# A change to a kernel

A Trainium2 kernel in raw Bass. Each change is traced through the code before it is run; then its result is given, and at the end why.

## The inputs

From the reference program:

~~~python
kernel_name = 'mk_gps_d1_gnn_r8_78e2d6'
~~~

The reference program's inputs, by name, type and shape:

~~~text
x: float32 [2500, 256]
src: int32 [42500]
dst: int32 [42500]
L0_gnn_W0: float32 [512, 256]
L0_gnn_b0: float32 [256]
L0_gnn_W1: float32 [512, 256]
L0_gnn_b1: float32 [256]
L0_gnn_W2: float32 [512, 256]
L0_gnn_b2: float32 [256]
L0_gnn_Wf: float32 [1024, 256]
L0_gnn_bf: float32 [256]
L0_mix_w_qkv: float32 [256, 768]
L0_mix_b_qkv: float32 [768]
L0_mix_kln_g: float32 [32]
L0_mix_kln_b: float32 [32]
L0_mix_vln_g: float32 [32]
L0_mix_vln_b: float32 [32]
L0_mix_w1: float32 [256, 256]
L0_mix_b1: float32 [256]
L0_mix_w2: float32 [256, 256]
L0_mix_b2: float32 [256]
L0_ffn_Wr: float32 [256, 8]
L0_ffn_br: float32 [8]
L0_ffn_ln_g: float32 [8, 256]
L0_ffn_ln_b: float32 [8, 256]
L0_ffn_W1: float32 [8, 256, 1024]
L0_ffn_b1: float32 [8, 1024]
L0_ffn_W2: float32 [8, 1024, 256]
L0_ffn_b2: float32 [8, 256]
~~~

## The kernel

This version passes the check below. Parts that the changes do not touch are left out, as marked.

~~~python
import contextlib
import numpy as np
import concourse.bass as bass
from concourse import mybir
ALU = mybir.AluOpType
ACT = mybir.ActivationFunctionType
AX_X = mybir.AxisListType.X
F32, F16 = mybir.dt.float32, mybir.dt.float16
I32, U32 = mybir.dt.int32, mybir.dt.uint32
P = 128
N = 2500
D = 256
KD = D // P
NT = (N + P - 1) // P
NP = NT * P
LAST = N - (NT - 1) * P
NC = NP // 512
E_ALL = 42500
NOWHERE = 4095
GW = 16
NG = NP // GW
GB = NG // 2
STEP = 16
WIN = 3 * P
NWIN = 2688
NS = NWIN // P
EC = (E_ALL + P - 1) // P
KEYS = NT * GW
PASSES = (E_ALL + WIN - 1) // WIN
GC = 512 // GW
SETS = 4
HEADS = 8
HC = D // HEADS
NE = 8
H = 1024
KH = H // P
TOPK = 2
NB = (TOPK * N + NE * (P - 1)) // P
SLOTS = NB * P
EPS = 1e-5
WS = 64.0
AT_B = NT * NP * 2
HALF = KD * NP * 2
def split_memory(mem):
    def view(off, dims, dt):
        size = 4 if dt in (F32, I32, U32) else 2
        n = int(np.prod(dims))
        v = mem[:, off // 2:(off + n * size) // 2]
        if dt != F16:
            v = v.bitcast(dt)
        if len(dims) == 2:
            v = v.rearrange("p (a b) -> p a b", b=dims[1])
        elif len(dims) == 3:
            v = v.rearrange("p (a b c) -> p a b c", b=dims[1], c=dims[2])
        elif len(dims) == 4:
            v = v.rearrange("p (a b c d) -> p a b c d", b=dims[1], c=dims[2], d=dims[3])
        return v
    return view
def build(nc, I, out):
    ctx = contextlib.ExitStack()
    with ctx:
        ctx.enter_context(nc.allow_non_contiguous_dma(reason="small parameter rows"))
        TOP = 211968
        mem = ctx.enter_context(nc.sbuf_tensor("mem", [P, TOP // 2], F16))
        view = split_memory(mem)
        ps = ctx.enter_context(nc.psum_tensor("ps", [P, 8, 512], F32))
        names = {}
        def S(name):
            if name not in names:
                names[name] = ctx.enter_context(nc.semaphore(name))
            return names[name]
        xslots = nc.dram_tensor("xslots", (SLOTS, D), F32).ap()
        yslots = nc.dram_tensor("yslots", (SLOTS, D), F32).ap()
        off = 0
        at = view(0, [NC * NT, 512], F16)
        ht_hi = view(AT_B, [KD, NP], F16)
# ... lines 77 to 82 left out
        ACC_B = AT_B + 4 * HALF
        acc = view(ACC_B, [NT, D], F32)
        WR_B = ACC_B + NT * D * 4
# ... lines 86 to 95 left out
        RC_B = WR_B + 24576
# ... lines 97 to 105 left out
        C_B = RC_B + 15360
# ... lines 107 to 109 left out
        ident = view(C_B, [P], F32)
# ... lines 111 to 114 left out
        mv = view(C_B + 2112, [NT, 2], F32)
        rstd = view(C_B + 2304, [NT], F32)
# ... lines 117 to 122 left out
        eps = view(C_B + 2464, [1], F32)
# ... lines 124 to 134 left out
        nmr = view(C_B + 2560, [NT], F32)
        std = view(C_B + 2640, [NT], F32)
        R_B = C_B + 2720 + 768
# ... lines 138 to 140 left out
        def temp(dims, dt):
            v = view(spot[0], dims, dt)
            spot[0] += -(-int(np.prod(dims)) * (2 if dt == F16 else 4) // 32) * 32
            assert spot[0] <= end[0]
            return v
        CHUNK = NT * 512 * 2
# ... lines 147 to 151 left out
        wkvc = temp([KD, 512], F32)
# ... lines 153 to 181 left out
        sk = temp([KD], F32)
        kst = temp([4, 16], F32)
        kst2 = temp([4, 16], F32)
        zero = temp([D], F32)
        ka, kb, kc, klo = (view(i * 3072, [2, WIN], F32) for i in range(4))
        ki = view(4 * 3072, [2, WIN], I32)
        st6 = view(R_B, [NT, 6], F32)
        EW = 16384
        w_e = [[view(EW * e, [KD, H], F16), view(EW * e + 4096, [KD, H], F16),
                view(EW * e + 8192, [KH, D], F16), view(EW * e + 12288, [KH, D], F16)] for e in range(NE)]
        W1_HI, W1_LO, W2_HI, W2_LO = (i * 2048 for i in range(4))
        EWN = EW // 2
        b2_all = view(NE * EW, [NE, D], F32)
        ew_raw = [view(8192 * i + 12288, [2048], F32) for i in range(2 * NE)]
        assert 8192 * (2 * NE - 1) + 12288 + 8192 <= ACC_B
        RAW_IN_AT = (AT_B - 12288) // 8192
        rt = [RC_B]
        def small(dims, dt=F32):
            v = view(rt[0], dims, dt)
            rt[0] += -(-int(np.prod(dims)) * 4 // 32) * 32
            return v
        logit, mx = small([NT, NE]), small([NT, NE])
        hot1, hot2, hot12 = small([NT, NE]), small([NT, NE]), small([NT, NE])
        top = small([NT, NE], U32)
        assert rt[0] <= RC_B + 12288
        rt[0] = R_B
        tot_a, tot_b, rank = small([NT, NE]), small([NT, NE]), small([NT, NE])
        topf = small([NT, 2])
        slot_f, slot = small([TOPK, NT]), small([TOPK, NT], U32)
        wgt = small([TOPK, NT])
        nblk, cum, cum2, base = small([NE]), small([NE]), small([NE]), small([NE])
        nblk_i = small([NE], I32)
        valid = small([1])
        blk = small([NB])
        blk_e = small([NB], I32)
        assert rt[0] <= TOP, rt[0]
        wr, br = view(R_B + 4096, [KD, NE], F32), view(R_B + 4096 + 64, [NE], F32)
        blk_ge = view(RC_B + 12288, [NB, NE], F32)
        xn2 = view(WR_B, [NT, D], F32)
        yT = view(RC_B + 12288, [2, KD, P], F32)
        xe = view(WR_B, [KD, P], F32)
        xe_hi, xe_lo = view(WR_B + 1024, [2, KD, P], F16), view(WR_B + 2048, [2, KD, P], F16)
        hf = view(WR_B + 3072, [2, KH, P], F32)
        h_hi, h_lo = view(WR_B + 11264, [2, KH, P], F16), view(WR_B + 15360, [2, KH, P], F16)
        x_in, y_out = view(WR_B + 19456, [2, D], F32), view(WR_B + 21504, [2, D], F32)
        w1_now = view(WR_B + 23552, [2, 2, KD, H], F16)
        assert WR_B + 23552 + 16384 <= C_B
        y1, y2 = view(0, [NT, D], F32), view(NT * D * 4, [NT, D], F32)
        PHASES1 = 3
        NPAIR = NB // 2
        BIAS_DMAS = 8
        X_PARTS = ((0, 6), (6, 13), (13, NT - 1))
        DEG_BANK = (0, 1, 4, 2, 3)
        X_BANK = (2, 3, 6, 7)
        G_BATCH, G_FOLD, G_H1, G_OUT = (8, 4, 4), (8, 4, 4), 4, 4
        OUT_BANK = (2, 3, 5)
# ... lines 238 to 242 left out
        BANK = (2, 3, 0, 1)
        def barrier(e):
            NBAR_i[e] = NBAR_i.get(e, 0) + 1
            e.drain().then_inc(S("phase"), 1)
            e.wait_ge(S("phase"), 5 * NBAR_i[e])
        NBAR_i = {}
        def unsorted(e):
            return e.value_load(bad[0:1, 0:1], min_val=0, max_val=1 << 20)
        block = ctx.enter_context(nc.Block())
        HALF_LIST = [(wd_hi[:, l], wd_lo[:, l], stg[:, l, 0:2]) for l in range(3)]
        HALF_LIST += [(wbf_hi[:, l, :, w], wbf_lo[:, l, :, w], stg[:, l, 2 + 2 * w:4 + 2 * w]) for l in range(3) for w in range(2)]
        HALF_LIST += [(wf3_hi, wf3_lo, stg3), (w2_hi, w2_lo, stgw2), (wkv_hi, wkv_lo, wkvc)]
        NSPLIT = len(HALF_LIST)
        def heads(v, first, n=8):
            return v.rearrange("p (h c) -> p h c", c=HC)
        def bc(v, dims):
            return v.to_broadcast(dims)
        @block.sync
        def _(sp):
            x = I["x"]
            sp.dma_start(samp_i, I["dsamp"]).then_inc(S("samp_in"), 16)
            sp.dma_start(pair, I["dpair"]).then_inc(S("pair_in"), 16)
            for q, (t0, t1) in enumerate(X_PARTS):
                sp.dma_start(acc[:, t0:t1, :], x[t0 * P:t1 * P, :].rearrange("(t p) d -> p t d", p=P)).then_inc(S(f"x_in{q}"), 16)
            sp.wait_ge(S("pad0"), 1)
            sp.dma_start(acc[0:LAST, NT - 1, :], x[(NT - 1) * P:N, :]).then_inc(S(f"x_in{len(X_PARTS) - 1}"), 16)
            sp.dma_start(wqkv, I["L0_mix_w_qkv"].rearrange("(r p) d -> p r d", p=P)).then_inc(S("wqkv_in"), 16)
            sp.dma_start(w1, I["L0_mix_w1"].rearrange("(r p) d -> p r d", p=P)).then_inc(S("w1_in"), 16)
            for l in range(3):
                sp.dma_start(stg[:, l, 0:4, :], I[f"L0_gnn_W{l}"].rearrange("(r p) d -> p r d", p=P)).then_inc(S("w_in"), 16)
                sp.dma_start(stg[:, l, 4:6, :], I["L0_gnn_Wf"][l * D:(l + 1) * D, :].rearrange("(r p) d -> p r d", p=P)).then_inc(S("w_in"), 16)
            sp.dma_start(stg3, I["L0_gnn_Wf"][3 * D:4 * D, :].rearrange("(r p) d -> p r d", p=P)).then_inc(S("w_in"), 16)
            sp.dma_start(stgw2, I["L0_mix_w2"].rearrange("(r p) d -> p r d", p=P)).then_inc(S("w_in"), 16)
            sp.wait_ge(S("consts"), 1)
            sp.wait_ge(S("wkvc"), 1)
            sp.dma_start(xslots.rearrange("(b p) d -> p b d", p=P), zero.rearrange("p (b d) -> p b d", b=1).to_broadcast([P, NB, D])).then_inc(S("slots_zero"), 16)
            sp.wait_ge(S("slots_zero"), 16)
            barrier(sp)
            with sp.If(unsorted(sp) > 0):
                with sp.Fori(0, PASSES) as q:
                    sp.wait_ge(S("any_read"), q + 1)
                    for tab, dst in ((I["srcw"], any_s), (I["dstw"], any_d)):
                        sp.dma_start(dst[0:GB], tab[bass.ds(q * (WIN // STEP), 1), :].to_broadcast([GB, WIN])).then_inc(S("any_in"), 16)
            sp.nop()
            barrier(sp)
            sp.dma_start(wr, I["L0_ffn_Wr"].rearrange("(k p) e -> p k e", p=P)).then_inc(S("wr_in"), 16)
            sp.dma_start(br, I["L0_ffn_br"].partition_broadcast(P)).then_inc(S("wr_in"), 16)
            sp.wait_ge(S("agg"), 3 * NC)
            for i in range(2 * NE):
                e, w = divmod(i, 2)
                if i == RAW_IN_AT:
                    sp.wait_ge(S("f3"), NT)
                src = (I["L0_ffn_W1"], I["L0_ffn_W2"])[w][e].rearrange("(k p) n -> p k n", p=P)
                sp.dma_start(ew_raw[i].rearrange("p (k n) -> p k n", k=(KD, KH)[w]), src).then_inc(S(f"ew_in{e}"), 16)
            barrier(sp)
            sp.wait_ge(S("ew_lo"), 2 * NE)
            sp.dma_start(b2_all, I["L0_ffn_b2"].rearrange("e d -> (e d)").partition_broadcast(P)).then_inc(S("b2_in"), 16)
            barrier(sp)
            def load(b, u):
                sp.wait_ge(S("e_turned"), b + 1)
                sp.dma_start(x_in[:, u], xslots[bass.ds(b * P, P), :]).then_inc(S(f"e_x{u}"), 16)
            load(0, 0)
            load(1, 1)
            with sp.Fori(0, NPAIR - 1) as bb:
                for u in range(2):
                    load(2 * bb + 2 + u, u)
            load(NB - 1, 0)
            barrier(sp)
            for t in range(NT):
                n = P if t < NT - 1 else LAST
                sp.wait_ge(S("final"), t + 1)
                sp.dma_start(out[t * P:t * P + n, :], acc[0:n, t, :]).then_inc(S("out"), 16)
            sp.wait_ge(S("out"), 16 * NT)
        @block.gpsimd
        def _(pool):
            pool.memset(ident, 0.0)
# ... lines 319 to 322 left out
            pool.memset(kv_n[:, :, D + P:D + P + 1], 1.0)
            pool.memset(kv_n[:, :, D + 2 * P + 1:D + 2 * P + 2], 1.0)
            pool.memset(blockdiag, 1.0 / N)
            pool.memset(zero, 0.0)
            pool.memset(stack, 0.0)
            pool.memset(eps, EPS).then_inc(S("fill"), 1)
            pool.iota(bounds, [[GW, NG + 2]], base=0, channel_multiplier=0, allow_small_or_imprecise_dtypes=True)
# ... lines 330 to 353 left out
            pool.tensor_tensor(acc, acc, xn, ALU.add).then_inc(S("acc"), 1)
            pool.wait_ge(S("bias_in"), 16 * BIAS_DMAS)
            pool.tensor_tensor(bout[:, 0], bout[:, 0], bout[:, 1], ALU.add).then_inc(S("acc"), 1)
            pool.wait_ge(S("acc"), 2)
            pool.tensor_tensor(acc, acc, bout[:, 0:1, :].to_broadcast([P, NT, D]), ALU.add).then_inc(S("acc"), 1)
# ... lines 359 to 375 left out
                        pool.tensor_tensor(tmp_p[:, f], tmp_p[:, f], has[:, c * 512:(c + 1) * 512], ALU.mult).then_inc(S("own_has"), 1)
            barrier(pool)
            pool.iota(blk, [[1, NB]], base=0, channel_multiplier=0, allow_small_or_imprecise_dtypes=True)
            pool.iota(valid, [[0, 1]], base=0, channel_multiplier=1, allow_small_or_imprecise_dtypes=True).then_inc(S("blk"), 1)
            pool.wait_ge(S("slots"), 1)
            pool.wait_ge(S("slots_zero"), 16)
            for t in range(NT):
                n = P if t < NT - 1 else LAST
                pool.wait_ge(S("xn2"), t + 1)
                for q in range(TOPK):
                    pool.indirect_dma_start(out=xslots, out_offset=bass.IndirectOffsetOnAxis(ap=slot[0:n, q, t:t + 1], axis=0),
                                            in_=xn2[0:n, t, :], in_offset=None).then_inc(S("scattered"), 16)
            pool.wait_ge(S("scattered"), 16 * NT * TOPK)
            barrier(pool)
            def store(b, u):
                pool.wait_ge(S("e_out"), b + 3)
                pool.dma_start(yslots[bass.ds(b * P, P), :], y_out[:, u]).then_inc(S(f"e_y{u}"), 16)
            with pool.Fori(0, NPAIR) as bb:
                for u in range(2):
                    store(2 * bb + u, u)
            store(NB - 1, 0)
            pool.wait_ge(S("e_y0"), 16 * (NPAIR + 1))
            pool.wait_ge(S("e_y1"), 16 * NPAIR)
            barrier(pool)
            for t in range(NT):
                n = P if t < NT - 1 else LAST
                for q, y_ in enumerate((y1, y2)):
                    pool.indirect_dma_start(out=y_[0:n, t, :], out_offset=None, in_=yslots,
                                            in_offset=bass.IndirectOffsetOnAxis(ap=slot[0:n, q, t:t + 1], axis=0)).then_inc(S(f"y_in{t // 2}"), 16)
        @block.vector
        def _(v):
            steps = [0]
            def step(ins):
                steps[0] += 1
                ins.then_inc(S("v_step"), 1)
                v.wait_ge(S("v_step"), steps[0])
# ... lines 412 to 646 left out
                    ins = v.bn_aggr(mv[:, t - 2, :], st6[:, t - 2, :])
            ins.then_inc(S("stats"), 1)
            barrier(v)
            v.wait_ge(S("std"), 2)
            step(v.reciprocal(rstd, std))
            for t in range(NT):
                v.tensor_scalar(xn2[:, t, :], acc[:, t, :], mv[:, t, 0:1], rstd[:, t:t + 1], ALU.subtract, ALU.mult).then_inc(S("y"), 1)
            for t in range(NT):
                v.wait_ge(S("y"), t + 1)
                v.bn_stats(st6[:, t, :], xn2[:, t, :]).then_inc(S("bn2"), 1)
# ... lines 657 to 661 left out
            v.wait_ge(S("std"), 3)
            step(v.reciprocal(rstd, std))
            v.scalar_tensor_tensor(nmr, mv[:, :, 0], -1.0, rstd, ALU.mult, ALU.mult).then_inc(S("nmr"), 1)
            v.wait_ge(S("logits"), NT)
            v.wait_ge(S("wr_in"), 32)
            step(v.tensor_tensor(logit, ps[:, 2, 0:NT * NE].rearrange("p (t e) -> p t e", e=NE),
                                 br.rearrange("p (o e) -> p o e", o=1).to_broadcast([P, NT, NE]), ALU.add))
# ... lines 669 to 710 left out
            step(v.tensor_tensor(hot2, hot2, rank, ALU.mult))
            v.tensor_reduce(slot_f[:, 0], hot1, AX_X, ALU.add)
            step(v.tensor_reduce(slot_f[:, 1], hot2, AX_X, ALU.add))
            v.tensor_copy(slot, slot_f).then_inc(S("slots"), 1)
            step(v.tensor_tensor(blk_ge, blk.rearrange("p (b o) -> p b o", o=1).to_broadcast([P, NB, NE]),
                                 cs.rearrange("p (o e) -> p o e", o=1).to_broadcast([P, NB, NE]), ALU.is_ge))
            step(v.tensor_reduce(blk, blk_ge, AX_X, ALU.add))
            v.tensor_scalar(blk_e, blk, float(NE - 1), None, ALU.min).then_inc(S("blk_e"), 1)
            v.wait_ge(S("blk_e"), 1)
            v.wait_ge(S("wexp"), 1)
            step(v.tensor_scalar(wgt[:, 0], wgt[:, 1], 1.0, None, ALU.add))
            step(v.reciprocal(wgt[:, 0], wgt[:, 0]))
            step(v.tensor_tensor(wgt[:, 1], wgt[:, 1], wgt[:, 0], ALU.mult))
            for i in range(2 * NE):
                e, w = divmod(i, 2)
                v.wait_ge(S("ew_hi"), i + 1)
                if i:
                    v.wait_ge(S("ew_lo"), i)
                v.scalar_tensor_tensor(w_e[e][2 * w + 1].rearrange("p k n -> p (k n)"), ew_raw[i], WS,
                                       w_e[e][2 * w].rearrange("p k n -> p (k n)"), ALU.mult, ALU.subtract).then_inc(S("ew_lo"), 1)
            v.sem_inc(S("e_xe"), 2)
            v.sem_inc(S("e_lo"), 2)
            v.sem_inc(S("e_out"), 2)
            barrier(v)
            def widen(b, u):
                e = v.value_load(blk_e[0:1, bass.ds(b, 1)], min_val=0, max_val=NE - 1)
                v.wait_ge(S("e_turned"), b + 3)
                v.wait_ge(S("e_h"), b + 1)
                v.wait_ge(S("e_xe"), b + 2)
                for k in range(KD):
                    gcol, bcol = cols[:, bass.ds(64 + KD * e + k, 1)], cols[:, bass.ds(80 + KD * e + k, 1)]
                    ins = v.tensor_scalar(xe[:, k], ps[:, 4 + u, k * P:(k + 1) * P], gcol, bcol, ALU.mult, ALU.add)
                ins.then_inc(S("e_xf"), 1)
                v.wait_ge(S("e_xf"), b + 1)
                v.tensor_copy(xe_hi[:, u], xe).then_inc(S("e_xw"), 1)
                v.wait_ge(S("e_xw"), b + 1)
                v.tensor_tensor(xe_lo[:, u], xe, xe_hi[:, u], ALU.subtract).then_inc(S("e_xe"), 1)
            def fetch(b, u):
                e = v.value_load(blk_e[0:1, bass.ds(b, 1)], min_val=0, max_val=NE - 1)
                v.wait_ge(S("e_h"), b + 1)
                v.tensor_copy(w1_now[:, u].rearrange("p s k h -> p (s k h)"), mem[:, bass.ds(e * EWN + W1_HI, 2 * KD * H)]).then_inc(S("e_w1"), 1)
            def low(b, u):
                v.wait_ge(S("e_hi"), b + 1)
                v.tensor_tensor(h_lo[:, u], hf[:, u], h_hi[:, u], ALU.subtract).then_inc(S("e_lo"), 1)
            def result(b, bb, u):
                e = v.value_load(blk_e[0:1, bass.ds(b, 1)], min_val=0, max_val=NE - 1)
                v.wait_ge(S("e_yp"), b + 3)
                if bb is not None:
                    v.wait_ge(S(f"e_y{u}"), 16 * bb)
                v.scalar_tensor_tensor(y_out[:, u:u + 1], ps[:, 6 + u:7 + u, 0:D], 1.0 / WS, b2_all[:, bass.ds(e, 1), :], ALU.mult, ALU.add).then_inc(S("e_out"), 1)
# ... lines 761 to 766 left out
            def two_blocks(bb, stores):
                fetch(2 * bb + 2, 0)
                widen(2 * bb + 2, 0)
                low(2 * bb + 1, 1)
                result(2 * bb, stores, 0)
                fetch(2 * bb + 3, 1)
                widen(2 * bb + 3, 1)
                low(2 * bb + 2, 0)
                result(2 * bb + 1, stores, 1)
            two_blocks(0, None)
            with v.Fori(1, NPAIR - 1) as bb:
                two_blocks(bb, bb)
            widen(NB - 1, 0)
            fetch(NB - 1, 0)
            low(NB - 2, 1)
            result(NB - 3, NPAIR - 1, 0)
            low(NB - 1, 0)
            result(NB - 2, NPAIR - 1, 1)
            result(NB - 1, NPAIR, 0)
            barrier(v)
            for t in range(NT):
                n = P if t < NT - 1 else LAST
                v.wait_ge(S(f"y_in{t // 2}"), 32 * TOPK)
                step(v.scalar_tensor_tensor(acc[0:n, t], y1[0:n, t], wgt[0:n, 0, t:t + 1], acc[0:n, t], ALU.mult, ALU.add))
                v.scalar_tensor_tensor(acc[0:n, t], y2[0:n, t], wgt[0:n, 1, t:t + 1], acc[0:n, t], ALU.mult, ALU.add).then_inc(S("final"), 1)
        @block.scalar
        def _(a):
# ... lines 794 to 823 left out
            def counts(g0, n):
                c = g0 // GC
                with a.Fori(0, n // SETS) as k:
                    for u in range(SETS):
                        a.wait_ge(S("grp_sum"), SETS * k + (g0 + u + 1 + SETS))
                        a.activation(at[:, c * NT:(c + 1) * NT, bass.ds(GW * SETS * k + GW * (g0 + u - c * GC), GW)],
                                     ps[:, 6 + u % 2, 0:KEYS].rearrange("p (s d) -> p s d", d=GW), ACT.Copy).then_inc(S("grp_free"), 1)
# ... lines 831 to 861 left out
                if f == 1:
                    counts(H10 + G_H1 * c, G_H1)
            a.wait_ge(S("h1_lo"), 2 * NC)
            a.wait_ge(S("slots_zero"), 16)
            for i in range(NT // 2):
                counts(OUT0 + G_OUT * i, G_OUT)
            counts(LAST0, NG - LAST0)
# ... lines 869 to 895 left out
            barrier(a)
            a.wait_ge(S("stats"), 2)
            a.activation(std, mv[:, :, 1], ACT.Sqrt, bias=eps[:, 0:1]).then_inc(S("std"), 1)
            for t in range(NT):
                a.wait_ge(S("yT"), t + 1)
                if t >= 2:
                    a.wait_ge(S("logits"), t - 1)
                a.activation(yT[:, t % 2], ps[:, t % 2, 0:D].rearrange("p (k n) -> p k n", k=KD), ACT.Copy).then_inc(S("yT_in"), 1)
            a.wait_ge(S("stats"), 3)
            a.wait_ge(S("y"), NT)
            a.activation(std, mv[:, :, 1], ACT.Sqrt, bias=eps[:, 0:1]).then_inc(S("std"), 1)
            a.wait_ge(S("nmr"), 1)
            for t in range(NT):
                a.activation(xn2[:, t, :], xn2[:, t, :], ACT.Identity, bias=nmr[:, t:t + 1], scale=rstd[:, t:t + 1]).then_inc(S("xn2"), 1)
            a.wait_ge(S("diff"), 1)
            a.activation(wgt[:, 1], wgt[:, 1], ACT.Exp).then_inc(S("wexp"), 1)
            for i in range(2 * NE):
                e, w = divmod(i, 2)
                a.wait_ge(S(f"ew_in{e}"), 32)
                if i >= 2:
                    a.wait_ge(S("ew_lo"), i - 1)
                a.activation(w_e[e][2 * w].rearrange("p k n -> p (k n)"), ew_raw[i], ACT.Copy, scale=WS).then_inc(S("ew_hi"), 1)
            a.sem_inc(S("e_gelu"), 2)
            barrier(a)
            a.preload_act_table(ACT.Gelu)
            def gelu(b, u):
                e = a.value_load(blk_e[0:1, bass.ds(b, 1)], min_val=0, max_val=NE - 1)
                a.wait_ge(S("e_h"), b + 3)
                a.wait_ge(S("e_lo"), b + 1)
                for j in range(KH):
                    ins = a.activation(hf[:, u, j], ps[:, 2 * u + j // 4, (j % 4) * P:(j % 4 + 1) * P], ACT.Gelu,
                                       bias=cols[:, bass.ds(KH * e + j, 1)], scale=1.0 / WS)
                ins.then_inc(S("e_gelu"), 1)
                a.wait_ge(S("e_gelu"), b + 3)
                a.wait_ge(S("e_yp"), b + 1)
                a.activation(h_hi[:, u], hf[:, u], ACT.Copy).then_inc(S("e_hi"), 1)
            with a.Fori(0, NPAIR) as bb:
                gelu(2 * bb, 0)
                gelu(2 * bb + 1, 1)
            gelu(NB - 1, 0)
            barrier(a)
        @block.tensor
        def _(pe):
            def three(out_, w_hi, w_lo, x_hi, x_lo, first, last):
                pe.matmul(out_, w_hi, x_hi, start=first, stop=False)
                pe.matmul(out_, w_hi, x_lo, start=False, stop=False)
                return pe.matmul(out_, w_lo, x_hi, start=False, stop=last)
# ... lines 943 to 980 left out
            def sums(g0, n):
                with pe.Fori(0, n // SETS) as k:
                    for u in range(SETS):
                        pe.wait_ge(S("hot"), SETS * k + (g0 + u + 2))
                        pe.wait_ge(S("grp_free"), SETS * k + (g0 + u + 1))
                        for j in range(3):
                            ins = pe.matmul(ps[:, 6 + u % 2, 0:KEYS], src_hot[:, u // 2, :, 3 * (u % 2) + j], key_hot[:, u, j, :], start=j == 0, stop=j == 2)
                        ins.then_inc(S("grp_sum"), 1)
            def degrees(c):
                pe.wait_ge(S("grp_free"), GC * (c + 1) + 2)
                for s_ in range(NT):
                    pe.matmul(ps[:, DEG_BANK[c], :], onesq, at[:, c * NT + s_, :], start=s_ == 0, stop=s_ == NT - 1)
# ... lines 993 to 995 left out
            def keys_values(b):
                if b:
                    pe.wait_ge(S("kv_z"), b)
                for t in range(4):
                    o = (4 * b + t) * P
                    for k in range(KD):
                        ins = three(ps[:, t, :], ht_hi[:, k, o:o + P], ht_lo[:, k, o:o + P], wkv_hi[:, k], wkv_lo[:, k], k == 0, k == KD - 1)
                ins.then_inc(S("kv"), 1)
# ... lines 1004 to 1134 left out
                ins.then_inc(S("f3"), 1)
            barrier(pe)
            pe.wait_ge(S("wr_in"), 32)
            for t in range(NT + 1):
                if t < NT:
                    pe.wait_ge(S("y"), t + 1)
                    if t >= 2:
                        pe.wait_ge(S("yT_in"), t - 1)
                    for k in range(KD):
                        ins = pe.transpose(ps[:, t % 2, k * P:(k + 1) * P], xn2[:, t, k * P:(k + 1) * P], ident)
                    ins.then_inc(S("yT"), 1)
                if t:
                    pe.wait_ge(S("yT_in"), t)
                    for k in range(KD):
                        ins = pe.matmul(ps[:, 2, (t - 1) * NE:t * NE], yT[:, (t - 1) % 2, k], wr[:, k], start=k == 0, stop=k == KD - 1)
                    ins.then_inc(S("logits"), 1)
            pe.wait_ge(S("hot12"), 1)
            h12 = hot12.rearrange("p t e -> p (t e)")
            pe.matmul(ps[:, 3, 0:NT * NE], below, h12, start=True, stop=True)
            pe.matmul(ps[:, 4, 0:NT * NE], ones, h12, start=True, stop=True).then_inc(S("ranks"), 1)
            pe.sem_inc(S("e_turned"), 2)
            pe.sem_inc(S("e_h"), 2)
            pe.sem_inc(S("e_yp"), 2)
            barrier(pe)
            def turn(b, bb, u):
                pe.wait_ge(S(f"e_x{u}"), 16 * (bb + 1))
                pe.wait_ge(S("e_xe"), b + 1)
                for k in range(KD):
                    ins = pe.transpose(ps[:, 4 + u, k * P:(k + 1) * P], x_in[:, u, k * P:(k + 1) * P], ident)
                ins.then_inc(S("e_turned"), 1)
            def hidden(b, u):
                pe.wait_ge(S("e_w1"), b + 1)
                pe.wait_ge(S("e_xe"), b + 3)
                pe.wait_ge(S("e_gelu"), b + 1)
                for j in range(KH):
                    for k in range(KD):
                        js = slice(j * P, (j + 1) * P)
                        ins = three(ps[:, 2 * u + j // 4, (j % 4) * P:(j % 4 + 1) * P], w1_now[:, u, 0, k, js], w1_now[:, u, 1, k, js],
                                    xe_hi[:, u, k], xe_lo[:, u, k], k == 0, k == KD - 1)
                ins.then_inc(S("e_h"), 1)
            def outward(b, u):
                e = pe.value_load(blk_e[0:1, bass.ds(b, 1)], min_val=0, max_val=NE - 1)
                pe.wait_ge(S("e_lo"), b + 3)
                pe.wait_ge(S("e_out"), b + 1)
                for j in range(KH):
                    o = e * EWN + j * D
                    ins = three(ps[:, 6 + u, 0:D], h_hi[:, u, j], h_lo[:, u, j], mem[:, bass.ds(o + W2_HI, D)], mem[:, bass.ds(o + W2_LO, D)],
                                j == 0, j == KH - 1)
                ins.then_inc(S("e_yp"), 1)
# ... lines 1184 to 1190 left out
                turn(2 * bb + 3, bb + 1, 1)
                hidden(2 * bb + 2, 0)
                outward(2 * bb + 1, 1)
            turn(NB - 1, NPAIR, 0)
            hidden(NB - 2, 1)
            outward(NB - 3, 0)
            hidden(NB - 1, 0)
            outward(NB - 2, 1)
            outward(NB - 1, 0)
            barrier(pe)
def lay_out(inputs):
    arrays = {k: np.ascontiguousarray(v) for k, v in inputs.items() if k not in ("src", "dst")}
    src, dst = np.asarray(inputs["src"]), np.asarray(inputs["dst"])
    size = STEP * (NWIN - 1) + WIN
    src_p = np.concatenate([src, np.zeros(size - E_ALL, src.dtype)])
    dst_p = np.concatenate([dst, np.full(size - E_ALL, NOWHERE, dst.dtype)])
    arrays["srcw"] = np.stack([src_p[i:i + WIN] for i in range(0, STEP * NWIN, STEP)])
    arrays["dstw"] = np.stack([dst_p[i:i + WIN] for i in range(0, STEP * NWIN, STEP)])
    arrays["dsamp"] = np.ascontiguousarray(dst_p[:STEP * NWIN:STEP].reshape(P, NS))
    arrays["dpair"] = np.stack([dst_p[i:i + EC + 1] for i in range(0, EC * P, EC)])
    return arrays
def kernel(**inputs):
# ... lines 1213 to 1216 left out
    aps = {k: nc.dram_tensor(k, a.shape, mybir.dt.from_np(a.dtype), kind="ExternalInput").ap() for k, a in arrays.items()}
    out = nc.dram_tensor("out", (N, D), F32, kind="ExternalOutput").ap()
# ... lines 1219 to 1222 left out
~~~

## The check

Each version is built for the chip and then run in the instruction-level simulator with its race detector on. The run must end, and the outputs must be finite and agree with the reference within bounds. A version can fail by a data race, a semaphore race, a deadlock, NaN or inf, wrong values, a read of memory that it has not written, or a refusal by the build. The simulator fills memory that was never written with NaN and refuses most reads of bytes that still belong to an earlier tile. The race detector takes semaphore waits and drains, with what follows from them, as order. Queue order serves between TensorE's matmuls and transposes, except in the row-tile case below; on another engine it does not order a compute instruction's write after an earlier compute instruction's read, whatever the distance. It also counts as data races, when nothing orders them, two engines on one PSUM bank and 32-partition quadrant, reads included; two matmuls from different row tiles of one tiling mode into one bank and quadrant; and two Pool instructions in which different Q7 cores both read or both write the same 16 partitions, the cores being counted from each operand's start partition. A wait on an engine's compute instruction covers its earlier compute instructions. Most reads of SBUF or PSUM bytes last written under another tensor's name are refused, padding included.

## Change 1, to the kernel above

~~~diff
--- before.py
+++ after.py
@@ -37,6 +37,7 @@
 TOPK = 2
 NB = (TOPK * N + NE * (P - 1)) // P
 SLOTS = NB * P
+NB_MAIN = 44
 EPS = 1e-5
 WS = 64.0
 AT_B = NT * NP * 2
@@ -69,8 +70,8 @@
             if name not in names:
                 names[name] = ctx.enter_context(nc.semaphore(name))
             return names[name]
-        xslots = nc.dram_tensor("xslots", (SLOTS, D), F32).ap()
-        yslots = nc.dram_tensor("yslots", (SLOTS, D), F32).ap()
+        xrows = nc.dram_tensor("xrows", (NP, D), F32).ap()
+        yrows = nc.dram_tensor("yrows", (TOPK * NP + SLOTS, D), F32).ap()
         off = 0
         at = view(0, [NC * NT, 512], F16)
         ht_hi = view(AT_B, [KD, NP], F16)
@@ -182,7 +183,6 @@
         sk = temp([KD], F32)
         kst = temp([4, 16], F32)
         kst2 = temp([4, 16], F32)
-        zero = temp([D], F32)
         ka, kb, kc, klo = (view(i * 3072, [2, WIN], F32) for i in range(4))
         ki = view(4 * 3072, [2, WIN], I32)
         st6 = view(R_B, [NT, 6], F32)
@@ -203,22 +203,31 @@
         logit, mx = small([NT, NE]), small([NT, NE])
         hot1, hot2, hot12 = small([NT, NE]), small([NT, NE]), small([NT, NE])
         top = small([NT, NE], U32)
-        assert rt[0] <= RC_B + 12288
+        iota_pos, iota_blk, y_free, node = small([P]), small([NB]), small([NB]), small([TOPK, NT])
+        TQ = 4 * TOPK
+        place_hot = [view(WR_B + 20480, [TQ, P], F32), small([TQ, P])]
+        blk_hot = [small([TQ, NB]), small([TQ, NB])]
+        slot_i, place_f, slot_blk = small([TOPK, NT], I32), small([TOPK, NT]), small([TOPK, NT])
+        found, second, unused = small([NB]), small([NB]), small([NB])
+        assert rt[0] <= RC_B + 13824
         rt[0] = R_B
         tot_a, tot_b, rank = small([NT, NE]), small([NT, NE]), small([NT, NE])
         topf = small([NT, 2])
-        slot_f, slot = small([TOPK, NT]), small([TOPK, NT], U32)
+        slot_f, slot = small([TOPK, NT]), small([TOPK, NT], I32)
         wgt = small([TOPK, NT])
         nblk, cum, cum2, base = small([NE]), small([NE]), small([NE]), small([NE])
         nblk_i = small([NE], I32)
         valid = small([1])
         blk = small([NB])
         blk_e = small([NB], I32)
-        assert rt[0] <= TOP, rt[0]
+        blk_n = small([1], I32)
+        x_row, y_row = small([NB], U32), small([NB], U32)
+        assert rt[0] <= R_B + 4096, rt[0]
+        assert NB_MAIN % 2 == 0
         wr, br = view(R_B + 4096, [KD, NE], F32), view(R_B + 4096 + 64, [NE], F32)
-        blk_ge = view(RC_B + 12288, [NB, NE], F32)
+        blk_ge = view(RC_B + 13824, [NB, NE], F32)
         xn2 = view(WR_B, [NT, D], F32)
-        yT = view(RC_B + 12288, [2, KD, P], F32)
+        yT = view(WR_B + 20480, [2, 2 * KD, P], F32)
         xe = view(WR_B, [KD, P], F32)
         xe_hi, xe_lo = view(WR_B + 1024, [2, KD, P], F16), view(WR_B + 2048, [2, KD, P], F16)
         hf = view(WR_B + 3072, [2, KH, P], F32)
@@ -228,8 +237,10 @@
         assert WR_B + 23552 + 16384 <= C_B
         y1, y2 = view(0, [NT, D], F32), view(NT * D * 4, [NT, D], F32)
         PHASES1 = 3
-        NPAIR = NB // 2
+        NPAIR = NB_MAIN // 2
         BIAS_DMAS = 8
+        STD_AT = 5
+        EARLY = 8
         X_PARTS = ((0, 6), (6, 13), (13, NT - 1))
         DEG_BANK = (0, 1, 4, 2, 3)
         X_BANK = (2, 3, 6, 7)
@@ -248,6 +259,8 @@
         NBAR_i = {}
         def unsorted(e):
             return e.value_load(bad[0:1, 0:1], min_val=0, max_val=1 << 20)
+        def blocks(e):
+            return e.value_load(blk_n[0:1, 0:1], min_val=0, max_val=NB)
         block = ctx.enter_context(nc.Block())
         HALF_LIST = [(wd_hi[:, l], wd_lo[:, l], stg[:, l, 0:2]) for l in range(3)]
         HALF_LIST += [(wbf_hi[:, l, :, w], wbf_lo[:, l, :, w], stg[:, l, 2 + 2 * w:4 + 2 * w]) for l in range(3) for w in range(2)]
@@ -273,10 +286,6 @@
                 sp.dma_start(stg[:, l, 4:6, :], I["L0_gnn_Wf"][l * D:(l + 1) * D, :].rearrange("(r p) d -> p r d", p=P)).then_inc(S("w_in"), 16)
             sp.dma_start(stg3, I["L0_gnn_Wf"][3 * D:4 * D, :].rearrange("(r p) d -> p r d", p=P)).then_inc(S("w_in"), 16)
             sp.dma_start(stgw2, I["L0_mix_w2"].rearrange("(r p) d -> p r d", p=P)).then_inc(S("w_in"), 16)
-            sp.wait_ge(S("consts"), 1)
-            sp.wait_ge(S("wkvc"), 1)
-            sp.dma_start(xslots.rearrange("(b p) d -> p b d", p=P), zero.rearrange("p (b d) -> p b d", b=1).to_broadcast([P, NB, D])).then_inc(S("slots_zero"), 16)
-            sp.wait_ge(S("slots_zero"), 16)
             barrier(sp)
             with sp.If(unsorted(sp) > 0):
                 with sp.Fori(0, PASSES) as q:
@@ -295,24 +304,28 @@
                 src = (I["L0_ffn_W1"], I["L0_ffn_W2"])[w][e].rearrange("(k p) n -> p k n", p=P)
                 sp.dma_start(ew_raw[i].rearrange("p (k n) -> p k n", k=(KD, KH)[w]), src).then_inc(S(f"ew_in{e}"), 16)
             barrier(sp)
+            for q in range(NC):
+                sp.wait_ge(S("xn2"), 4 * (q + 1))
+                sp.dma_start(xrows[q * 512:(q + 1) * 512, :].rearrange("(t p) d -> p t d", p=P), xn2[:, 4 * q:4 * q + 4, :]).then_inc(S("xrows"), 16)
             sp.wait_ge(S("ew_lo"), 2 * NE)
             sp.dma_start(b2_all, I["L0_ffn_b2"].rearrange("e d -> (e d)").partition_broadcast(P)).then_inc(S("b2_in"), 16)
             barrier(sp)
-            def load(b, u):
-                sp.wait_ge(S("e_turned"), b + 1)
-                sp.dma_start(x_in[:, u], xslots[bass.ds(b * P, P), :]).then_inc(S(f"e_x{u}"), 16)
-            load(0, 0)
-            load(1, 1)
-            with sp.Fori(0, NPAIR - 1) as bb:
-                for u in range(2):
-                    load(2 * bb + 2 + u, u)
-            load(NB - 1, 0)
             barrier(sp)
-            for t in range(NT):
-                n = P if t < NT - 1 else LAST
-                sp.wait_ge(S("final"), t + 1)
-                sp.dma_start(out[t * P:t * P + n, :], acc[0:n, t, :]).then_inc(S("out"), 16)
-            sp.wait_ge(S("out"), 16 * NT)
+            for c in range(NC):
+                for q, y_ in enumerate((y1, y2)):
+                    rows = min(512, N - c * 512)
+                    full = rows // P
+                    r0 = q * NP + c * 512
+                    sp.dma_start(y_[:, 4 * c:4 * c + full, :], yrows[r0:r0 + full * P, :].rearrange("(t p) d -> p t d", p=P)).then_inc(S(f"y_in{c}"), 16)
+                    if rows % P:
+                        sp.dma_start(y_[0:LAST, NT - 1, :], yrows[r0 + full * P:r0 + rows, :]).then_inc(S(f"y_in{c}"), 16)
+            for c in range(NC):
+                sp.wait_ge(S("final"), 4 * (c + 1))
+                if c < NC - 1:
+                    sp.dma_start(out[c * 512:(c + 1) * 512, :].rearrange("(t p) d -> p t d", p=P), acc[:, 4 * c:4 * c + 4, :]).then_inc(S("out"), 16)
+            sp.dma_start(out[4 * (NC - 1) * P:(NT - 1) * P, :].rearrange("(t p) d -> p t d", p=P), acc[:, 4 * (NC - 1):NT - 1, :]).then_inc(S("out"), 16)
+            sp.dma_start(out[(NT - 1) * P:N, :], acc[0:LAST, NT - 1, :]).then_inc(S("out"), 16)
+            sp.wait_ge(S("out"), 16 * (NC + 1))
         @block.gpsimd
         def _(pool):
             pool.memset(ident, 0.0)
@@ -323,7 +336,6 @@
             pool.memset(kv_n[:, :, D + P:D + P + 1], 1.0)
             pool.memset(kv_n[:, :, D + 2 * P + 1:D + 2 * P + 2], 1.0)
             pool.memset(blockdiag, 1.0 / N)
-            pool.memset(zero, 0.0)
             pool.memset(stack, 0.0)
             pool.memset(eps, EPS).then_inc(S("fill"), 1)
             pool.iota(bounds, [[GW, NG + 2]], base=0, channel_multiplier=0, allow_small_or_imprecise_dtypes=True)
@@ -376,32 +388,37 @@
                         pool.tensor_tensor(tmp_p[:, f], tmp_p[:, f], has[:, c * 512:(c + 1) * 512], ALU.mult).then_inc(S("own_has"), 1)
             barrier(pool)
             pool.iota(blk, [[1, NB]], base=0, channel_multiplier=0, allow_small_or_imprecise_dtypes=True)
+            pool.iota(iota_pos, [[1, P]], base=0, channel_multiplier=0, allow_small_or_imprecise_dtypes=True)
+            pool.iota(iota_blk, [[1, NB]], base=0, channel_multiplier=0, allow_small_or_imprecise_dtypes=True)
+            pool.iota(y_free, [[P, NB]], base=TOPK * NP + 1, channel_multiplier=1, allow_small_or_imprecise_dtypes=True)
+            pool.iota(node, [[NP, TOPK], [P, NT]], base=1, channel_multiplier=1, allow_small_or_imprecise_dtypes=True)
             pool.iota(valid, [[0, 1]], base=0, channel_multiplier=1, allow_small_or_imprecise_dtypes=True).then_inc(S("blk"), 1)
-            pool.wait_ge(S("slots"), 1)
-            pool.wait_ge(S("slots_zero"), 16)
-            for t in range(NT):
-                n = P if t < NT - 1 else LAST
-                pool.wait_ge(S("xn2"), t + 1)
-                for q in range(TOPK):
-                    pool.indirect_dma_start(out=xslots, out_offset=bass.IndirectOffsetOnAxis(ap=slot[0:n, q, t:t + 1], axis=0),
-                                            in_=xn2[0:n, t, :], in_offset=None).then_inc(S("scattered"), 16)
-            pool.wait_ge(S("scattered"), 16 * NT * TOPK)
             barrier(pool)
-            def store(b, u):
+            def gather(b):
+                pool.wait_ge(S("e_turned"), b + 1)
+                pool.indirect_dma_start(out=x_in[:, b % 2], out_offset=None, in_=xrows,
+                                        in_offset=bass.IndirectOffsetOnAxis(ap=x_row[:, b:b + 1], axis=0)).then_inc(S(f"e_x{b % 2}"), 16)
+            def scatter(b):
                 pool.wait_ge(S("e_out"), b + 3)
-                pool.dma_start(yslots[bass.ds(b * P, P), :], y_out[:, u]).then_inc(S(f"e_y{u}"), 16)
-            with pool.Fori(0, NPAIR) as bb:
-                for u in range(2):
-                    store(2 * bb + u, u)
-            store(NB - 1, 0)
-            pool.wait_ge(S("e_y0"), 16 * (NPAIR + 1))
-            pool.wait_ge(S("e_y1"), 16 * NPAIR)
+                pool.indirect_dma_start(out=yrows, out_offset=bass.IndirectOffsetOnAxis(ap=y_row[:, b:b + 1], axis=0),
+                                        in_=y_out[:, b % 2], in_offset=None).then_inc(S(f"e_y{b % 2}"), 16)
+            pool.wait_ge(S("xrows"), 16 * NC)
+            for b in range(4):
+                gather(b)
+            for b in range(NB_MAIN):
+                if b + 4 < NB_MAIN:
+                    gather(b + 4)
+                scatter(b)
+            for u in range(2):
+                pool.wait_ge(S(f"e_y{u}"), 16 * NPAIR)
+            with pool.If(blocks(pool) > NB_MAIN):
+                for b in range(NB_MAIN, NB):
+                    gather(b)
+                    scatter(b)
+                pool.wait_ge(S("e_y0"), 16 * ((NB + 1) // 2))
+                pool.wait_ge(S("e_y1"), 16 * (NB // 2))
+            pool.nop()
             barrier(pool)
-            for t in range(NT):
-                n = P if t < NT - 1 else LAST
-                for q, y_ in enumerate((y1, y2)):
-                    pool.indirect_dma_start(out=y_[0:n, t, :], out_offset=None, in_=yslots,
-                                            in_offset=bass.IndirectOffsetOnAxis(ap=slot[0:n, q, t:t + 1], axis=0)).then_inc(S(f"y_in{t // 2}"), 16)
         @block.vector
         def _(v):
             steps = [0]
@@ -647,10 +664,16 @@
                     ins = v.bn_aggr(mv[:, t - 2, :], st6[:, t - 2, :])
             ins.then_inc(S("stats"), 1)
             barrier(v)
+            def low_weights(i):
+                e, w = divmod(i, 2)
+                v.wait_ge(S("ew_hi"), i + 1)
+                if i:
+                    v.wait_ge(S("ew_lo"), i)
+                v.scalar_tensor_tensor(w_e[e][2 * w + 1].rearrange("p k n -> p (k n)"), ew_raw[i], WS,
+                                       w_e[e][2 * w].rearrange("p k n -> p (k n)"), ALU.mult, ALU.subtract).then_inc(S("ew_lo"), 1)
             v.wait_ge(S("std"), 2)
             step(v.reciprocal(rstd, std))
-            for t in range(NT):
-                v.tensor_scalar(xn2[:, t, :], acc[:, t, :], mv[:, t, 0:1], rstd[:, t:t + 1], ALU.subtract, ALU.mult).then_inc(S("y"), 1)
+            v.scalar_tensor_tensor(nmr, mv[:, :, 0], -1.0, rstd, ALU.mult, ALU.mult).then_inc(S("nmr"), 1)
             for t in range(NT):
                 v.wait_ge(S("y"), t + 1)
                 v.bn_stats(st6[:, t, :], xn2[:, t, :]).then_inc(S("bn2"), 1)
@@ -662,7 +685,9 @@
             v.wait_ge(S("std"), 3)
             step(v.reciprocal(rstd, std))
             v.scalar_tensor_tensor(nmr, mv[:, :, 0], -1.0, rstd, ALU.mult, ALU.mult).then_inc(S("nmr"), 1)
-            v.wait_ge(S("logits"), NT)
+            for i in range(EARLY):
+                low_weights(i)
+            v.wait_ge(S("logits"), NT // 2)
             v.wait_ge(S("wr_in"), 32)
             step(v.tensor_tensor(logit, ps[:, 2, 0:NT * NE].rearrange("p (t e) -> p t e", e=NE),
                                  br.rearrange("p (o e) -> p o e", o=1).to_broadcast([P, NT, NE]), ALU.add))
@@ -711,23 +736,44 @@
             step(v.tensor_tensor(hot2, hot2, rank, ALU.mult))
             v.tensor_reduce(slot_f[:, 0], hot1, AX_X, ALU.add)
             step(v.tensor_reduce(slot_f[:, 1], hot2, AX_X, ALU.add))
-            v.tensor_copy(slot, slot_f).then_inc(S("slots"), 1)
+            step(v.tensor_copy(slot_i, slot_f))
+            v.tensor_scalar(slot, slot_i, 7, None, ALU.logical_shift_right)
+            step(v.tensor_scalar(slot_i, slot_i, P - 1, None, ALU.bitwise_and))
+            v.tensor_copy(slot_blk, slot)
+            step(v.tensor_copy(place_f, slot_i))
+            for c in range(NC):
+                hot_p = place_hot[c % 2].rearrange("p (q t) n -> p q t n", q=TOPK)
+                hot_b = blk_hot[c % 2].rearrange("p (q t) n -> p q t n", q=TOPK)
+                def spread(col, n):
+                    return col[:, :, 4 * c:4 * c + 4].rearrange("p q (t o) -> p q t o", o=1).to_broadcast([P, TOPK, 4, n])
+                def along(row, n):
+                    return row.rearrange("p (q t n) -> p q t n", q=1, t=1).to_broadcast([P, TOPK, 4, n])
+                if c >= 2:
+                    v.wait_ge(S("found"), c - 1)
+                step(v.tensor_tensor(hot_b, along(iota_blk, NB), spread(slot_blk, NB), ALU.is_equal))
+                v.tensor_tensor(hot_p, along(iota_pos, P), spread(place_f, P), ALU.is_equal)
+                v.tensor_tensor(hot_b, hot_b, spread(node, NB), ALU.mult).then_inc(S("place"), 1)
+                low_weights(EARLY + c)
             step(v.tensor_tensor(blk_ge, blk.rearrange("p (b o) -> p b o", o=1).to_broadcast([P, NB, NE]),
                                  cs.rearrange("p (o e) -> p o e", o=1).to_broadcast([P, NB, NE]), ALU.is_ge))
             step(v.tensor_reduce(blk, blk_ge, AX_X, ALU.add))
-            v.tensor_scalar(blk_e, blk, float(NE - 1), None, ALU.min).then_inc(S("blk_e"), 1)
+            v.tensor_scalar(blk_e, blk, float(NE - 1), None, ALU.min)
+            v.tensor_copy(blk_n, cs[:, NE - 1:NE]).then_inc(S("blk_e"), 1)
+            v.wait_ge(S("found"), NC)
+            step(v.tensor_copy(found, ps[:, 5, 0:NB]))
+            v.tensor_scalar(second, found, NP + 0.5, -float(NP), ALU.is_gt, ALU.mult)
+            step(v.tensor_scalar(unused, found, 0.5, None, ALU.is_lt))
+            step(v.tensor_tensor(unused, unused, y_free, ALU.mult))
+            step(v.tensor_tensor(second, second, found, ALU.add))
+            v.scalar_tensor_tensor(y_row, found, -1.0, unused, ALU.add, ALU.add)
+            step(v.tensor_scalar(x_row, second, -1.0, 0.0, ALU.add, ALU.max))
             v.wait_ge(S("blk_e"), 1)
             v.wait_ge(S("wexp"), 1)
             step(v.tensor_scalar(wgt[:, 0], wgt[:, 1], 1.0, None, ALU.add))
             step(v.reciprocal(wgt[:, 0], wgt[:, 0]))
             step(v.tensor_tensor(wgt[:, 1], wgt[:, 1], wgt[:, 0], ALU.mult))
-            for i in range(2 * NE):
-                e, w = divmod(i, 2)
-                v.wait_ge(S("ew_hi"), i + 1)
-                if i:
-                    v.wait_ge(S("ew_lo"), i)
-                v.scalar_tensor_tensor(w_e[e][2 * w + 1].rearrange("p k n -> p (k n)"), ew_raw[i], WS,
-                                       w_e[e][2 * w].rearrange("p k n -> p (k n)"), ALU.mult, ALU.subtract).then_inc(S("ew_lo"), 1)
+            for i in range(EARLY + NC, 2 * NE):
+                low_weights(i)
             v.sem_inc(S("e_xe"), 2)
             v.sem_inc(S("e_lo"), 2)
             v.sem_inc(S("e_out"), 2)
@@ -776,17 +822,21 @@
             two_blocks(0, None)
             with v.Fori(1, NPAIR - 1) as bb:
                 two_blocks(bb, bb)
-            widen(NB - 1, 0)
-            fetch(NB - 1, 0)
-            low(NB - 2, 1)
-            result(NB - 3, NPAIR - 1, 0)
-            low(NB - 1, 0)
-            result(NB - 2, NPAIR - 1, 1)
-            result(NB - 1, NPAIR, 0)
+            low(NB_MAIN - 1, 1)
+            result(NB_MAIN - 2, NPAIR - 1, 0)
+            result(NB_MAIN - 1, NPAIR - 1, 1)
+            with v.If(blocks(v) > NB_MAIN):
+                for b in range(NB_MAIN, NB):
+                    fetch(b, b % 2)
+                    widen(b, b % 2)
+                    low(b, b % 2)
+                    result(b, b // 2, b % 2)
+            v.nop()
             barrier(v)
             for t in range(NT):
                 n = P if t < NT - 1 else LAST
-                v.wait_ge(S(f"y_in{t // 2}"), 32 * TOPK)
+                if t % 4 == 0:
+                    v.wait_ge(S(f"y_in{t // 4}"), 16 * TOPK * (1 if t < NT - 4 else 2))
                 step(v.scalar_tensor_tensor(acc[0:n, t], y1[0:n, t], wgt[0:n, 0, t:t + 1], acc[0:n, t], ALU.mult, ALU.add))
                 v.scalar_tensor_tensor(acc[0:n, t], y2[0:n, t], wgt[0:n, 1, t:t + 1], acc[0:n, t], ALU.mult, ALU.add).then_inc(S("final"), 1)
         @block.scalar
@@ -862,7 +912,6 @@
                 if f == 1:
                     counts(H10 + G_H1 * c, G_H1)
             a.wait_ge(S("h1_lo"), 2 * NC)
-            a.wait_ge(S("slots_zero"), 16)
             for i in range(NT // 2):
                 counts(OUT0 + G_OUT * i, G_OUT)
             counts(LAST0, NG - LAST0)
@@ -896,25 +945,32 @@
             barrier(a)
             a.wait_ge(S("stats"), 2)
             a.activation(std, mv[:, :, 1], ACT.Sqrt, bias=eps[:, 0:1]).then_inc(S("std"), 1)
-            for t in range(NT):
-                a.wait_ge(S("yT"), t + 1)
-                if t >= 2:
-                    a.wait_ge(S("logits"), t - 1)
-                a.activation(yT[:, t % 2], ps[:, t % 2, 0:D].rearrange("p (k n) -> p k n", k=KD), ACT.Copy).then_inc(S("yT_in"), 1)
-            a.wait_ge(S("stats"), 3)
-            a.wait_ge(S("y"), NT)
-            a.activation(std, mv[:, :, 1], ACT.Sqrt, bias=eps[:, 0:1]).then_inc(S("std"), 1)
             a.wait_ge(S("nmr"), 1)
             for t in range(NT):
-                a.activation(xn2[:, t, :], xn2[:, t, :], ACT.Identity, bias=nmr[:, t:t + 1], scale=rstd[:, t:t + 1]).then_inc(S("xn2"), 1)
-            a.wait_ge(S("diff"), 1)
-            a.activation(wgt[:, 1], wgt[:, 1], ACT.Exp).then_inc(S("wexp"), 1)
-            for i in range(2 * NE):
+                a.activation(xn2[:, t, :], acc[:, t, :], ACT.Identity, bias=nmr[:, t:t + 1], scale=rstd[:, t:t + 1]).then_inc(S("y"), 1)
+            def high_weights(i):
                 e, w = divmod(i, 2)
                 a.wait_ge(S(f"ew_in{e}"), 32)
                 if i >= 2:
                     a.wait_ge(S("ew_lo"), i - 1)
                 a.activation(w_e[e][2 * w].rearrange("p k n -> p (k n)"), ew_raw[i], ACT.Copy, scale=WS).then_inc(S("ew_hi"), 1)
+            for h in range(NT // 2):
+                if h == STD_AT:
+                    a.wait_ge(S("stats"), 3)
+                    a.activation(std, mv[:, :, 1], ACT.Sqrt, bias=eps[:, 0:1]).then_inc(S("std"), 1)
+                elif 1 <= h <= EARLY + 1:
+                    high_weights(h - 1 if h < STD_AT else h - 2)
+                a.wait_ge(S("yT"), h + 1)
+                if h >= 2:
+                    a.wait_ge(S("logits"), h - 1)
+                a.activation(yT[:, h % 2], ps[:, h % 2, :].rearrange("p (k n) -> p k n", n=P), ACT.Copy).then_inc(S("yT_in"), 1)
+            a.wait_ge(S("nmr"), 2)
+            for t in range(NT):
+                a.activation(xn2[:, t, :], xn2[:, t, :], ACT.Identity, bias=nmr[:, t:t + 1], scale=rstd[:, t:t + 1]).then_inc(S("xn2"), 1)
+            a.wait_ge(S("diff"), 1)
+            a.activation(wgt[:, 1], wgt[:, 1], ACT.Exp).then_inc(S("wexp"), 1)
+            for i in range(EARLY, 2 * NE):
+                high_weights(i)
             a.sem_inc(S("e_gelu"), 2)
             barrier(a)
             a.preload_act_table(ACT.Gelu)
@@ -932,7 +988,10 @@
             with a.Fori(0, NPAIR) as bb:
                 gelu(2 * bb, 0)
                 gelu(2 * bb + 1, 1)
-            gelu(NB - 1, 0)
+            with a.If(blocks(a) > NB_MAIN):
+                for b in range(NB_MAIN, NB):
+                    gelu(b, b % 2)
+            a.nop()
             barrier(a)
         @block.tensor
         def _(pe):
@@ -1135,23 +1194,32 @@
                 ins.then_inc(S("f3"), 1)
             barrier(pe)
             pe.wait_ge(S("wr_in"), 32)
-            for t in range(NT + 1):
-                if t < NT:
-                    pe.wait_ge(S("y"), t + 1)
-                    if t >= 2:
-                        pe.wait_ge(S("yT_in"), t - 1)
-                    for k in range(KD):
-                        ins = pe.transpose(ps[:, t % 2, k * P:(k + 1) * P], xn2[:, t, k * P:(k + 1) * P], ident)
+            for h in range(NT // 2 + 1):
+                if h < NT // 2:
+                    pe.wait_ge(S("y"), 2 * h + 2)
+                    if h >= 2:
+                        pe.wait_ge(S("yT_in"), h - 1)
+                    for i in range(2 * KD):
+                        t, k = 2 * h + i // KD, i % KD
+                        ins = pe.transpose(ps[:, h % 2, i * P:(i + 1) * P], xn2[:, t, k * P:(k + 1) * P], ident)
                     ins.then_inc(S("yT"), 1)
-                if t:
-                    pe.wait_ge(S("yT_in"), t)
-                    for k in range(KD):
-                        ins = pe.matmul(ps[:, 2, (t - 1) * NE:t * NE], yT[:, (t - 1) % 2, k], wr[:, k], start=k == 0, stop=k == KD - 1)
+                if h:
+                    pe.wait_ge(S("yT_in"), h)
+                    for i in range(2 * KD):
+                        t, k = 2 * (h - 1) + i // KD, i % KD
+                        ins = pe.matmul(ps[:, 2, t * NE:(t + 1) * NE], yT[:, (h - 1) % 2, i], wr[:, k], start=k == 0, stop=k == KD - 1)
                     ins.then_inc(S("logits"), 1)
             pe.wait_ge(S("hot12"), 1)
             h12 = hot12.rearrange("p t e -> p (t e)")
             pe.matmul(ps[:, 3, 0:NT * NE], below, h12, start=True, stop=True)
             pe.matmul(ps[:, 4, 0:NT * NE], ones, h12, start=True, stop=True).then_inc(S("ranks"), 1)
+            for c in range(NC):
+                pe.wait_ge(S("place"), c + 1)
+                for i in range(TQ):
+                    n = P if 4 * c + i % 4 < NT - 1 else LAST
+                    ins = pe.matmul(ps[:, 5, 0:NB], place_hot[c % 2][0:n, i], blk_hot[c % 2][0:n, i],
+                                    start=c == 0 and i == 0, stop=c == NC - 1 and i == TQ - 1)
+                ins.then_inc(S("found"), 1)
             pe.sem_inc(S("e_turned"), 2)
             pe.sem_inc(S("e_h"), 2)
             pe.sem_inc(S("e_yp"), 2)
@@ -1191,12 +1259,15 @@
                 turn(2 * bb + 3, bb + 1, 1)
                 hidden(2 * bb + 2, 0)
                 outward(2 * bb + 1, 1)
-            turn(NB - 1, NPAIR, 0)
-            hidden(NB - 2, 1)
-            outward(NB - 3, 0)
-            hidden(NB - 1, 0)
-            outward(NB - 2, 1)
-            outward(NB - 1, 0)
+            hidden(NB_MAIN - 1, 1)
+            outward(NB_MAIN - 2, 0)
+            outward(NB_MAIN - 1, 1)
+            with pe.If(blocks(pe) > NB_MAIN):
+                for b in range(NB_MAIN, NB):
+                    turn(b, b // 2, b % 2)
+                    hidden(b, b % 2)
+                    outward(b, b % 2)
+            pe.nop()
             barrier(pe)
 def lay_out(inputs):
     arrays = {k: np.ascontiguousarray(v) for k, v in inputs.items() if k not in ("src", "dst")}
~~~

### Trace

1. Hunks in order.
- `NB_MAIN = 44` added; NB = (5000 + 1016)//128 = 47, NC = 5, NT = 20.
- `xslots`/`yslots` become `xrows` (2560 rows) and `yrows` (5120 + 6016 rows).
- `zero` removed from `temp`.
- New `small` tensors; `place_hot[0]` and `yT` at `WR_B + 20480`; `blk_ge` moved to `RC_B + 13824`.
- `NPAIR = 22`, `STD_AT = 5`, `EARLY = 8`, `blocks(e)` reads `blk_n`.
- SP: zero-fill DMA removed with its waits on `consts`, `wkvc`, `slots_zero`.
- SP: `xn2` stored to `xrows`; loads of `y1`, `y2`; output in chunks.
- Pool: memset of `zero` removed; four iotas; `gather`, `scatter`.
- DVE: `low_weights`, first `nmr`, slot tables, tail under `If`, final waits.
- ACT: wait on `slots_zero` removed; first normalisation; `high_weights` in the `yT` loop; wait on `y` removed.
- PE: tiles in pairs, `found` matmuls into bank 5, tail under `If`.

2. Space. From `RC_B`: five of 640 and `top` 640 = 3840; `iota_pos` 512, `iota_blk` 192, `y_free` 192, `node` 160 give 4896; `place_hot[1]` 4096 gives 8992; `blk_hot` 2 × 1504 gives 12000; three of 160 give 12480; three of 192 give 13056, below 13824. `blk_ge` ends at 13824 + 1504 = 15328, inside 15360. From `R_B`: 1920 + 640 + 160 + 32 + 384 + 32 + 384 = 3552, below 4096. `yT` is 2·4·128·4 = 4096 bytes, from the end of `xn2` (20480) to `RC_B` (24576). The asserts hold.

3. Removed zero-fill, and the waits that leave with it. SP no longer waits on `consts` and `wkvc`; its next statement is `barrier(sp)`, so no SP access loses cover. ACT's `a.wait_ge(S("slots_zero"), 16)` stood before `counts(OUT0 ...)`, which writes `at`. Did it also order those writes after the read of `wkvc`? That chain ran `wkvc` → SP → DMA → ACT. Where `temp` lies and what `h1_lo` covers is in lines left out. The visible reader it protected, the DMA from `zero`, is gone.

4. First normalisation. ACT writes `std` (2); DVE waits, steps `reciprocal(rstd, std)`, writes `nmr`, increments `nmr` to 1. ACT waits `nmr` 1 and writes `xn2[:, t]` with `y`. DVE's `bn_stats` waits `y` t+1. Does the second `bn_aggr` overwrite `mv` while the first `nmr` instruction reads it? ACT waited `nmr` 1 before any `y`, and `bn_stats` follows `y`; the `bn_aggr` lines are left out, and `bn2` is incremented for them. The second `reciprocal` waits `std` 3, which ACT issues after all twenty activations that read `rstd` and `nmr`; that wait covers them.

5. Removed `a.wait_ge(S("y"), NT)`. The second Sqrt overwrites `std`, read by the first reciprocal; `nmr` 1 already follows that read. The in-place activations read `xn2` that ACT wrote itself: ACT waits `yT` 10 at h = 9, and PE waited `y` 20 before it. The same wait covers PE's transposes of `xn2`, and `stats` 3 covers `bn_stats`.

6. Can the `yT` loop deadlock? `high_weights` arguments: h = 1..4 give 0..3, h = 5 the Sqrt, h = 6..9 give 4..7. `high_weights(i)` holds `if i >= 2: a.wait_ge(S("ew_lo"), i - 1)`. At h = 3, i = 2, so ACT waits `ew_lo` ≥ 1. The only increment of `ew_lo` is in `low_weights`. DVE's first call is in `for i in range(EARLY): low_weights(i)`, which stands after `v.wait_ge(S("std"), 3)`.

7. Values of `std`. The wait for 2 follows the first Sqrt after this barrier, so one increment lies in an earlier phase, and the passing code reaches 3 with its second Sqrt here. In the changed code the third increment is only at `if h == STD_AT`, h = 5, later in ACT's stream than h = 3. The left-out DVE lines 657 to 661 are untouched and `low_weights` did not exist there. So ACT at h = 3 waits `ew_lo` 1; DVE waits `std` 3 before `low_weights(0)`; ACT gives `std` 3 only at h = 5. Both waits are in program order on their own sequencers, so the cycle holds on every schedule. PE stops too: h = 4 passes `yT_in` ≥ 3, then `pe.wait_ge(S("yT_in"), 4)` needs ACT's copy at h = 3.

8. Anything earlier than the cycle? At h = 1, 2 ACT writes `w_e[0][0]` (bytes 0..4096) and `w_e[0][2]` (8192..12288), reading `ew_raw[0]` (12288..20480) and `ew_raw[1]` after `ew_in0` 32. The writes miss both raw buffers, and earlier users of those bytes lie before the barrier. PSUM: PE writes bank h%2 after `yT_in` h−1; ACT reads it after `yT` h+1; logits go to bank 2, unread until `logits` 10. `yT[:, 0]` at h = 2 waits `logits` 1. Pool's iotas write bytes of `RC_B` and `R_B` that nothing else visible touches before `blk`; they only write, each from partition 0. SP sits at `xn2` 4. No race precedes the stop.

9. Build. New operands: shifts on I32 with `slot` now I32, DVE reading bank 5 as its single PSUM input, four-dimensional broadcasts, matmuls with K = 68 and 47 columns, indirect DMAs on Pool with U32 offsets. The Trainium skill, "DMA: Bandwidth & Descriptors", places indirect DMAs on GpSimd, which matches. Whether the builder accepts the integer immediates of the shift, the Trainium skill does not say.

10. Remaining places, beyond the cycle. `gather(2)` overwrites `x_in[:, 0]` after `e_turned` 3, which is the preset 2 plus turn 0. `scatter(0)` stands behind `gather(4)`, which needs turn 2; turn 2 needs only `e_xe` 3, so it can proceed. `result(4)` needs scatter 2 behind `gather(6)`, turn 4, issued before it. Row indices: `found` − 1 is q·2560 + node; unused slots go to 5120 + 128b + p, all distinct. `y_in4` receives four DMAs, 64, as waited at t = 16. Barrier counts on SP and Pool are unchanged. The DVE write of `place_hot[0]` over `yT` follows `logits` 10.

11. Weighing. The wait cycle of steps 6 and 7 is certain on every schedule and is met at ACT's h = 3, before the routing and expert phases. The open points are step 3 and step 9, neither shown as a fault by printed lines. The forecast is a deadlock between `a.wait_ge(S("ew_lo"), 1)` and `v.wait_ge(S("std"), 3)`.

Verdict before the run: it deadlocks (chance of passing: 2 in 100).

### Result

The version deadlocked.

~~~text
DeadlockException: Deadlock detected!
simulate(): machine quiescent with 25 timeline(s) still parked — deadlock:
  Core 0: ACT waits for DVE, DVE waits for ACT.
  The program has branches, so an instruction said to be still to come may never run.
  Core 0: ACT is stuck at I-5557 (Activation, kernel.py:956): ew_lo (Sem125) is 0 and must be >= 1. DVE I-3049 (TensorScalarPtr, kernel.py:672) would add 1, but comes 2 instructions after I-3045, where DVE is stuck; 15 more instructions would add to it.
  Core 0: DVE is stuck at I-3045 (Reciprocal, kernel.py:686): std (Sem161) is 2 and must be >= 3. ACT I
~~~

## Trying a fix

Steps 6 and 7 found this: ACT waits for `ew_lo` 1 (is 0), DVE for `std` 3 (is 2); the message is cut after "ACT I". The Sqrt must precede `high_weights(2)`. Separately, the unstepped shift reads `slot_i`, which the next DVE line overwrites; `step` orders the two.

~~~diff
--- before.py
+++ after.py
@@ -240,5 +240,5 @@
         NPAIR = NB_MAIN // 2
         BIAS_DMAS = 8
-        STD_AT = 5
+        STD_AT = 3
         EARLY = 8
         X_PARTS = ((0, 6), (6, 13), (13, NT - 1))
@@ -738,5 +738,5 @@
             step(v.tensor_reduce(slot_f[:, 1], hot2, AX_X, ALU.add))
             step(v.tensor_copy(slot_i, slot_f))
-            v.tensor_scalar(slot, slot_i, 7, None, ALU.logical_shift_right)
+            step(v.tensor_scalar(slot, slot_i, 7, None, ALU.logical_shift_right))
             step(v.tensor_scalar(slot_i, slot_i, P - 1, None, ALU.bitwise_and))
             v.tensor_copy(slot_blk, slot)
~~~

With `STD_AT = 3`, h = 1, 2 give `high_weights` 0, 1, h = 3 gives the Sqrt, and h = 4 to 9 give 2 to 7, so no index is lost. `stats` 3 needs only the issued `y` activations, so DVE reaches `low_weights(0)`. The added `step` closes a write after an unordered read. The routing code, the integer shifts and the block phase have not run yet, and left-out lines may hide another fault. Chance of passing: 77 in 100.

The patched version passed the check.

The run confirms the new place of the Sqrt; the patched version was not run on a chip. "The Sqrt must precede `high_weights(2)`" is too strong: `low_weights(0)` and `low_weights(1)` ahead of `v.wait_ge(S("std"), 3)` would also break the cycle. The `step` on the shift has no part in the deadlock. It rests on the stated rule of the check that queue order on DVE does not order a write after an earlier read.

## Why change 1 failed

The rule comes from the code: a wait stops its engine's stream, so an increment placed after it cannot arrive before the wait is met. Before the change all `high_weights` work came after the second Sqrt.

A chip would hang too (not run): the cycle lies in program order, and the Trainium skill, "Debugging Trainium Hangs", names unsatisfiable semaphore waits as a cause of hangs.

The trace in hindsight. Steps 6 and 7 decided it, naming both waits and both values.

One clause of step 10 is false: "turn 2 needs only `e_xe` 3". `turn` also waits on `e_x0` reaching 16·(1 + 1) = 32, that is `gather(2)`. That gather is issued before `gather(4)`, so the conclusion stands.

Steps 3, 4 and 7 rested partly on left-out lines; the message confirms `std` at 2. The failing version ran, so the build doubt of step 9 is closed. The patched version keeps the removed `slots_zero` wait of step 3 and the `mv` overwrite of step 4 as the change left them, and neither raises a race in the simulator. No step took up the shift's read of `slot_i` before the next DVE line overwrites it, so step 11 is wrong to count only steps 3 and 9 as open points. By the stated rule of the check queue order does not order that pair; the deadlock stopped the run before it.

To carry over. When calls that carry their own waits are moved earlier into another loop, list the loop's trips in order. For each wait, check that the other engine's increment does not stand behind a wait that this engine satisfies only later in its own stream, as on a later trip.
